# Start-up of the fields kernel: first weight loads moved to the sync queue, and the early weight-split schedule and first left-operand copies reordered

A Trainium2 kernel in raw Bass, reviewed for correctness before it was run.

## The reference

~~~python
import numpy as np
import jax
import jax.numpy as jnp
def _softmax(x, axis=-1):
    return jax.nn.softmax(x, axis=axis)
def _gelu(x):
    return jax.nn.gelu(x, approximate=True)
def _silu(x):
    return jax.nn.silu(x)
def _sigmoid(x):
    return jax.nn.sigmoid(x)
def _layernorm(x, axis=-1, eps=1e-05):
    m = jnp.mean(x, axis=axis, keepdims=True)
    v = jnp.var(x, axis=axis, keepdims=True)
    return (x - m) / jnp.sqrt(v + eps)
def _scatter_add(tgt, idx, src, axis=0):
    return tgt.at[idx].add(src)
def _segment_sum(src, seg, n):
    return jax.ops.segment_sum(src, seg, n)
kernel_name = 'mk_rec_standalone_d1_rec_r8_cf7125'
def setup_inputs(seed: int=0):
    np.random.seed(seed)
    _w = jnp.asarray
    def _rec_inputs():
        import jax
        import jax.numpy as jnp
        _rk = jax.random.key(seed)
        r_x = -0.000292821 + 1.00034 * jax.random.normal(jax.random.fold_in(_rk, 1), (2048, 32, 64), jnp.float32)
        return r_x
    r_x = _rec_inputs()
    def _L0_rec_setup():
        import itertools
        import jax, jax.numpy as jnp
        import numpy as np
        N_DIM = 32
        EMB = 64
        PAIRS = np.array(list(itertools.combinations(range(N_DIM), 2)))
        IDX_I = jnp.asarray(PAIRS[:, 0])
        IDX_J = jnp.asarray(PAIRS[:, 1])
        key = jax.random.key(seed)
        k1, k2 = jax.random.split(key)
        x = jax.random.normal(k1, (256, N_DIM, EMB), dtype=jnp.float32)
        W = jax.random.normal(k2, (len(PAIRS), EMB, EMB), dtype=jnp.float32) * (1.0 / np.sqrt(EMB))
        return {'x': x, 'W': W}
    _L0_rec_all = _L0_rec_setup()
    _L0_rec_in = {k: v for k, v in _L0_rec_all.items() if k in ('W',)}
    del _L0_rec_all
    return {'r_x': r_x, 'L0_rec_W': _L0_rec_in['W']}
def reference(r_x, L0_rec_W):
    import jax
    import jax.numpy as jnp
    def _L0_rec_ref(x, W):
        import itertools
        import jax, jax.numpy as jnp
        import numpy as np
        N_DIM = 32
        EMB = 64
        PAIRS = np.array(list(itertools.combinations(range(N_DIM), 2)))
        IDX_I = jnp.asarray(PAIRS[:, 0])
        IDX_J = jnp.asarray(PAIRS[:, 1])
        xi = x[:, IDX_I]
        xj = x[:, IDX_J]
        out = jnp.einsum('bpe,pfe->bpf', xi, W) * xj
        return out
    y = _L0_rec_ref(r_x, L0_rec_W)
    return y
_drawn_inputs = setup_inputs
def setup_inputs(seed=0):
    import zlib
    import numpy as np
    out = dict(_drawn_inputs(seed))
    spreads = {}
    factors = {}
    for name, (base, spread) in spreads.items():
        noise = np.random.default_rng([zlib.crc32(name.encode()), seed]).standard_normal(out[name].shape)
        drawn = base * np.exp(spread * noise) if base else spread * noise
        out[name] = jnp.asarray(drawn.astype(out[name].dtype))
    for name, factor in factors.items():
        out[name] = (out[name] * factor).astype(out[name].dtype)
    return out
~~~

## The kernel before

This version passed the check below.

~~~python
from contextlib import ExitStack
import concourse.bass as bass
from concourse import mybir
F32 = mybir.dt.float32
F32R = mybir.dt.float32r
ALU = mybir.AluOpType
P = 128
N = 32
E = 64
H = E
M = N // 2
PAIRS = N * (N - 1) // 2
BANK = 512 // E
STEP = 2 * BANK
PSLOTS = 3
CHUNKS = 16
CHUNK = PAIRS // CHUNKS
RING = 4
LOOP = RING * CHUNK
BLOCK = 16
BLOCKS = PAIRS // BLOCK
WBUFS = 3
GROUP = 4
GROUPS = N // GROUP
LEFTS = 8
AHEAD = 3
def first_pair(i):
    return i * (2 * N - i - 1) // 2
def plan():
    runs = []
    for i in range(N - 1):
        a, end = first_pair(i), first_pair(i + 1)
        while a < end:
            b = min(end, (a // LOOP + 1) * LOOP)
            parts = -(-(b - a) // STEP)
            size = -(-(b - a) // parts)
            b = min(b, a + size)
            runs.append((i, i + 1 + a - first_pair(i), b - a, a))
            a = b
    steps = []
    for k, r in enumerate(runs):
        rest = len(runs) - k
        joins = steps and sum(q[2] for q in steps[-1]) + r[2] <= STEP and r[3] % LOOP
        if joins and r[2] < BANK and len(steps) + rest > NSTEP:
            steps[-1].append(r)
        else:
            steps.append([r])
    return steps
NSTEP = 45
STEPS = plan()
assert len(STEPS) == NSTEP and NSTEP % PSLOTS == 0 and STEP * 4 > LOOP // 4
STEP_OF = [k for k, s in enumerate(STEPS) for r in s for _ in range(r[2])]
COUPLE_END = [STEP_OF[first_pair(2 * m + 2) - 1 if m < M - 1 else PAIRS - 1] for m in range(M)]
COUPLE_START = [STEP_OF[first_pair(2 * m)] for m in range(M)]
def flip_plan():
    plan, at = {}, -1
    for m in list(range(4, M)) + list(range(M, M + 4)):
        at += 2 if m < LEFTS else 1
        if m >= LEFTS:
            at = max(at, COUPLE_END[m - LEFTS] + 1)
        assert at < (NSTEP if m >= M else COUPLE_START[m] - 1)
        plan[at] = (m % M, m >= M)
    return plan
FLIPS = flip_plan()
def fields_kernel(nc, x, w, out):
    TILES = x.shape[0] // P
    assert TILES % 2 == 0 and TILES >= 4
    x_rows = x.rearrange("b n e -> b (n e)")
    out_rows = out.rearrange("b p f -> b (p f)")
    w_blocks = w.rearrange("k e n -> (k e) n")
    with ExitStack() as ctx:
        def sb(name, shape, dt=F32):
            return ctx.enter_context(nc.sbuf_tensor(name, shape, dt))
        def sem(name):
            return ctx.enter_context(nc.semaphore(name))
        w_parts = sb("w_parts", [P, PAIRS * E], F32R)
        w_raw = [sb(f"w_raw{k}", [P, BLOCK * E]) for k in range(WBUFS)]
        x_sb = [sb(f"x_sb{k}", [P, N * E]) for k in range(2)]
        x_high = [sb(f"x_high{k}", [P, GROUP * 2 * E], F32R) for k in range(2)]
        x_low = [sb(f"x_low{k}", [P, GROUP * 2 * E]) for k in range(2)]
        left = sb("left", [P, LEFTS, 4, P], F32R)
        staging = sb("staging", [P, LOOP * E])
        ident = sb("ident", [P, P])
        products = [ctx.enter_context(nc.psum_tensor(f"products{k}", [P, STEP * E], F32)) for k in range(PSLOTS)]
        flip_bank = [ctx.enter_context(nc.psum_tensor(f"flip_bank{k}", [P, 4, P], F32)) for k in range(2)]
        w_in = [sem(f"w_in{k}") for k in range(WBUFS)]
        w_high_set = sem("w_high_set")
        w_low_set = sem("w_low_set")
        x0_in = [sem(f"x0_in{k}") for k in range(2)]
        x_in = [sem(f"x_in{k}") for k in range(2)]
        ones_set = sem("ones_set")
        ident_set = sem("ident_set")
        x_high_set = sem("x_high_set")
        x_low_set = sem("x_low_set")
        flipped = sem("flipped")
        left_set = sem("left_set")
        multiplied = sem("multiplied")
        drained = sem("drained")
        stored = [sem(f"stored{k}") for k in range(RING)]
        block = ctx.enter_context(nc.Block())
        def each_tile(eng, tile):
            tile(0, 0, 0, True, False)
            with eng.Fori(0, TILES // 2 - 1) as i:
                tile(2 * i + 1, i, 1, False, False)
                tile(2 * i + 2, i + 1, 0, False, False)
            tile(TILES - 1, TILES // 2 - 1, 1, False, True)
        def blocks_for(k):
            def reach(k):
                r = STEPS[min(k, NSTEP - 1)][-1]
                return -(-(r[3] + r[2]) // BLOCK)
            return range(0 if k == 0 else reach(k - 1 + AHEAD), reach(k + AHEAD))
        def raw(n):
            own = slice(0, H) if n % 2 == 0 else slice(H, P)
            other = slice(H, P) if n % 2 == 0 else slice(0, H)
            return w_raw[n // 2 % WBUFS][own, :], own, other
        def load_w(g):
            n = min(P, BLOCKS * E - g * P)
            nc.gpsimd.dma_start(w_raw[g % WBUFS][0:n, :], w_blocks[g * P:g * P + n, :]).then_inc(w_in[g % WBUFS], 16)
        def cols(n):
            return slice(n * BLOCK * E, (n + 1) * BLOCK * E)
        def fields(buf, g):
            ap = x_sb[buf][:, g * GROUP * E:(g + 1) * GROUP * E]
            return bass.AP(ap.tensor, ap.offset, [list(ap.ap[0]), [E, GROUP], [0, 2], [1, E]])
        def twice(ap):
            return ap.rearrange("b (n d e) -> b n d e", d=2, e=E)
        def wait_x(eng, turn, buf, first):
            if first:
                eng.wait_ge(x0_in[0], 16)
                eng.wait_ge(x0_in[1], 16)
            else:
                eng.wait_ge(x_in[buf], 16 * (turn if buf == 0 else turn + 1))
        @block.sync
        def _(sp):
            part = GROUP * E
            sp.dma_start(x_sb[0][:, 0:part], x_rows[0:P, 0:part]).then_inc(x0_in[0], 16)
            sp.dma_start(x_sb[0][:, part:N * E], x_rows[0:P, part:N * E]).then_inc(x0_in[1], 16)
            def tile(t, turn, buf, first, last):
                for c in range(CHUNKS):
                    k = STEP_OF[(c + 1) * CHUNK - 1]
                    sp.wait_ge(drained, t * NSTEP + k + 1)
                    r = c % RING
                    sp.dma_start(out_rows[bass.ds(t * P, P), c * CHUNK * E:(c + 1) * CHUNK * E],
                                 staging[:, r * CHUNK * E:(r + 1) * CHUNK * E]).then_inc(stored[r], 16)
                    if c == 1 and not last:
                        sp.dma_start(x_sb[1 - buf][:, :],
                                     x_rows[bass.ds((t + 1) * P, P), :]).then_inc(x_in[1 - buf], 16)
            each_tile(sp, tile)
            for r in range(RING):
                sp.wait_ge(stored[r], 16 * TILES * (CHUNKS // RING))
        @block.gpsimd
        def _(pool):
            for g in range(WBUFS):
                load_w(g)
            nc.gpsimd.memset(ident[:], 1.0).then_inc(ones_set, 1)
            pool.wait_ge(ones_set, 1)
            nc.gpsimd.affine_select(out=ident[:], in_=ident[:], compare_op=ALU.is_equal, fill=0.0, base=0,
                                    pattern=[[-1, P]], channel_multiplier=1).then_inc(ident_set, 1)
            def low(t, buf, g):
                pool.wait_ge(x_high_set, t * GROUPS + g + 1)
                nc.gpsimd.tensor_tensor(twice(x_low[g % 2][:, :]), fields(buf, g),
                                        twice(x_high[g % 2][:, :].bitcast(F32)), ALU.subtract).then_inc(x_low_set, 1)
            for g in range(4):
                low(0, 0, g)
            def tile(t, turn, buf, first, last):
                for k in range(NSTEP):
                    if first:
                        for n in blocks_for(k):
                            if n % 2 == 1 and n // 2 + WBUFS < -(-BLOCKS // 2):
                                pool.wait_ge(w_low_set, n + 1)
                                load_w(n // 2 + WBUFS)
                    if k in FLIPS:
                        m, following = FLIPS[k]
                        if m % 2 == 1 and not (following and last):
                            g = m // 2 + 2 + following * GROUPS
                            if g < GROUPS or not last:
                                low(t + g // GROUPS, (buf + g // GROUPS) % 2, g % GROUPS)
            each_tile(pool, tile)
        @block.scalar
        def _(act):
            def high(t, buf, g):
                nc.scalar.copy(twice(x_high[g % 2][:, :]), fields(buf, g)).then_inc(x_high_set, 1)
            def copy_left(t, m):
                act.wait_ge(flipped, t * M + m + 1)
                nc.scalar.copy(left[:, m % LEFTS, :, :], flip_bank[m % 2][:, :, :]).then_inc(left_set, 1)
            def w_high(n):
                act.wait_ge(w_in[n // 2 % WBUFS], 16 * (n // 2 // WBUFS + 1))
                src, own, other = raw(n)
                nc.scalar.copy(w_parts[own, cols(n)], src).then_inc(w_high_set, 1)
            act.wait_ge(x0_in[0], 16)
            high(0, 0, 0)
            for n in blocks_for(0):
                if n < 2:
                    w_high(n)
            act.wait_ge(x0_in[1], 16)
            high(0, 0, 1)
            for m in range(4):
                copy_left(0, m)
                if m % 2 == 1:
                    high(0, 0, 2 + m // 2)
            for n in blocks_for(0):
                if n >= 2:
                    w_high(n)
            def tile(t, turn, buf, first, last):
                for k in range(NSTEP):
                    if first and k > 0:
                        for n in blocks_for(k):
                            w_high(n)
                    if k not in FLIPS:
                        continue
                    m, following = FLIPS[k]
                    if following and last:
                        continue
                    copy_left(t + following, m)
                    if m % 2 == 1:
                        g = m // 2 + 2
                        if g < GROUPS:
                            high(t + following, (buf + following) % 2, g)
                        elif g >= GROUPS and not last:
                            if g == GROUPS:
                                wait_x(act, (turn + 1) if buf == 1 else turn, 1 - buf, False)
                            high(t + 1, 1 - buf, g - GROUPS)
            each_tile(act, tile)
        @block.tensor
        def _(pe):
            def flip(t, m, begins=False):
                if m % 2 == 0:
                    pe.wait_ge(x_low_set, t * GROUPS + m // 2 + 1)
                if not (begins and m < 2):
                    pe.wait_ge(left_set, t * M + m - 1)
                g = m // 2
                for q in range(4):
                    part = (x_high if q < 2 else x_low)[g % 2]
                    a = (2 * (m % 2) + q % 2) * 2 * E
                    src = part[:, a:a + 2 * E]
                    done = nc.tensor.transpose(flip_bank[m % 2][:, q, :], src.bitcast(F32) if q < 2 else src, ident[:])
                done.then_inc(flipped, 1)
            pe.wait_ge(ident_set, 1)
            for m in range(4):
                flip(0, m, begins=True)
            def tile(t, turn, buf, first, last):
                couple = -1
                for k, runs in enumerate(STEPS):
                    if first:
                        end = runs[-1][3] + runs[-1][2]
                        pe.wait_ge(w_low_set, -(-end // BLOCK))
                    if not first or k >= PSLOTS:
                        pe.wait_ge(drained, t * NSTEP + k - PSLOTS + 1)
                    if runs[-1][0] // 2 > couple:
                        couple = runs[-1][0] // 2
                        pe.wait_ge(left_set, t * M + couple + 1)
                    place = 0
                    for i, j, n, pair in runs:
                        while n > 0:
                            cut = min(n, BANK - place % BANK)
                            for part in range(2):
                                done = nc.tensor.matmul(products[k % PSLOTS][:, place * E:(place + cut) * E],
                                                        left[:, i // 2 % LEFTS, 2 * part + i % 2, :],
                                                        w_parts[:, pair * E:(pair + cut) * E],
                                                        start=(part == 0), stop=(part == 1))
                            place, pair, n = place + cut, pair + cut, n - cut
                    done.then_inc(multiplied, 1)
                    if k in FLIPS:
                        m, following = FLIPS[k]
                        if not (following and last):
                            flip(t + following, m)
            each_tile(pe, tile)
        @block.vector
        def _(dve):
            def tile(t, turn, buf, first, last):
                wait_x(dve, turn, buf, first)
                fresh = 0
                for k, runs in enumerate(STEPS):
                    if first:
                        for n in blocks_for(k):
                            dve.wait_ge(w_high_set, n + 1)
                            src, own, other = raw(n)
                            nc.vector.tensor_tensor(w_parts[other, cols(n)], src,
                                                    w_parts[own, cols(n)].bitcast(F32),
                                                    ALU.subtract).then_inc(w_low_set, 1)
                    end = runs[-1][3] + runs[-1][2]
                    while fresh * CHUNK < end:
                        if not (first and fresh < RING):
                            dve.wait_ge(stored[fresh % RING], 16 * (t * (CHUNKS // RING) + fresh // RING))
                        fresh += 1
                    dve.wait_ge(multiplied, t * NSTEP + k + 1)
                    place = 0
                    for i, j, n, pair in runs:
                        at = pair % LOOP
                        done = nc.vector.tensor_tensor(staging[:, at * E:(at + n) * E],
                                                       products[k % PSLOTS][:, place * E:(place + n) * E],
                                                       x_sb[buf][:, j * E:(j + n) * E], ALU.mult)
                        place += n
                    done.then_inc(drained, 1)
            each_tile(dve, tile)
def kernel(r_x, L0_rec_W):
    import numpy as np
    import concourse.bacc as bacc
    from concourse.bass_utils import run_bass_kernel_spmd
    x = np.ascontiguousarray(r_x)
    w = np.asarray(L0_rec_W).reshape(BLOCKS, BLOCK, E, E).transpose(0, 3, 1, 2)
    w = np.ascontiguousarray(w.reshape(BLOCKS, E, BLOCK * E))
    nc = bacc.Bacc("TRN2", target_bir_lowering=False, num_devices=1)
    x_in = nc.dram_tensor("x", x.shape, F32, kind="ExternalInput")
    w_in = nc.dram_tensor("w", w.shape, F32, kind="ExternalInput")
    out = nc.dram_tensor("out", (x.shape[0], PAIRS, E), F32, kind="ExternalOutput")
    fields_kernel(nc, x_in.ap(), w_in.ap(), out.ap())
    r = run_bass_kernel_spmd(nc, [{"x": x, "w": w}], core_ids=[0])
    return r.results[0]["out"]
~~~

## The change

The change shortens the time before the first matmul. The first three weight groups are loaded from the sync queue, interleaved with the first x tile and counted on their own `first_w_in` semaphores, while gpsimd keeps the later groups on `w_in`. The weight look-ahead now ramps up, two blocks each at steps 0, 1 and 2, instead of splitting four blocks before step 0. The scalar engine copies the first flipped couple before it waits for the rest of x.

~~~diff
--- before.py
+++ after.py
@@ -82,8 +82,9 @@
         staging = sb("staging", [P, LOOP * E])
         ident = sb("ident", [P, P])
         products = [ctx.enter_context(nc.psum_tensor(f"products{k}", [P, STEP * E], F32)) for k in range(PSLOTS)]
         flip_bank = [ctx.enter_context(nc.psum_tensor(f"flip_bank{k}", [P, 4, P], F32)) for k in range(2)]
+        first_w_in = [sem(f"first_w_in{k}") for k in range(WBUFS)]
         w_in = [sem(f"w_in{k}") for k in range(WBUFS)]
         w_high_set = sem("w_high_set")
         w_low_set = sem("w_low_set")
         x0_in = [sem(f"x0_in{k}") for k in range(2)]
@@ -105,18 +106,18 @@
                 tile(2 * i + 2, i + 1, 0, False, False)
             tile(TILES - 1, TILES // 2 - 1, 1, False, True)
         def blocks_for(k):
             def reach(k):
-                r = STEPS[min(k, NSTEP - 1)][-1]
+                r = STEPS[min(k + AHEAD, 2 * k + 1, NSTEP - 1)][-1]
                 return -(-(r[3] + r[2]) // BLOCK)
-            return range(0 if k == 0 else reach(k - 1 + AHEAD), reach(k + AHEAD))
+            return range(0 if k == 0 else reach(k - 1), reach(k))
         def raw(n):
             own = slice(0, H) if n % 2 == 0 else slice(H, P)
             other = slice(H, P) if n % 2 == 0 else slice(0, H)
             return w_raw[n // 2 % WBUFS][own, :], own, other
-        def load_w(g):
+        def load_w(eng, g, arrived):
             n = min(P, BLOCKS * E - g * P)
-            nc.gpsimd.dma_start(w_raw[g % WBUFS][0:n, :], w_blocks[g * P:g * P + n, :]).then_inc(w_in[g % WBUFS], 16)
+            eng.dma_start(w_raw[g % WBUFS][0:n, :], w_blocks[g * P:g * P + n, :]).then_inc(arrived[g % WBUFS], 16)
         def cols(n):
             return slice(n * BLOCK * E, (n + 1) * BLOCK * E)
         def fields(buf, g):
             ap = x_sb[buf][:, g * GROUP * E:(g + 1) * GROUP * E]
@@ -132,9 +133,12 @@
         @block.sync
         def _(sp):
             part = GROUP * E
             sp.dma_start(x_sb[0][:, 0:part], x_rows[0:P, 0:part]).then_inc(x0_in[0], 16)
+            load_w(sp, 0, first_w_in)
             sp.dma_start(x_sb[0][:, part:N * E], x_rows[0:P, part:N * E]).then_inc(x0_in[1], 16)
+            for g in range(1, WBUFS):
+                load_w(sp, g, first_w_in)
             def tile(t, turn, buf, first, last):
                 for c in range(CHUNKS):
                     k = STEP_OF[(c + 1) * CHUNK - 1]
                     sp.wait_ge(drained, t * NSTEP + k + 1)
@@ -148,10 +152,8 @@
             for r in range(RING):
                 sp.wait_ge(stored[r], 16 * TILES * (CHUNKS // RING))
         @block.gpsimd
         def _(pool):
-            for g in range(WBUFS):
-                load_w(g)
             nc.gpsimd.memset(ident[:], 1.0).then_inc(ones_set, 1)
             pool.wait_ge(ones_set, 1)
             nc.gpsimd.affine_select(out=ident[:], in_=ident[:], compare_op=ALU.is_equal, fill=0.0, base=0,
                                     pattern=[[-1, P]], channel_multiplier=1).then_inc(ident_set, 1)
@@ -166,9 +168,9 @@
                     if first:
                         for n in blocks_for(k):
                             if n % 2 == 1 and n // 2 + WBUFS < -(-BLOCKS // 2):
                                 pool.wait_ge(w_low_set, n + 1)
-                                load_w(n // 2 + WBUFS)
+                                load_w(nc.gpsimd, n // 2 + WBUFS, w_in)
                     if k in FLIPS:
                         m, following = FLIPS[k]
                         if m % 2 == 1 and not (following and last):
                             g = m // 2 + 2 + following * GROUPS
@@ -182,25 +184,27 @@
             def copy_left(t, m):
                 act.wait_ge(flipped, t * M + m + 1)
                 nc.scalar.copy(left[:, m % LEFTS, :, :], flip_bank[m % 2][:, :, :]).then_inc(left_set, 1)
             def w_high(n):
-                act.wait_ge(w_in[n // 2 % WBUFS], 16 * (n // 2 // WBUFS + 1))
+                g = n // 2
+                if g < WBUFS:
+                    act.wait_ge(first_w_in[g], 16)
+                else:
+                    act.wait_ge(w_in[g % WBUFS], 16 * (g // WBUFS))
                 src, own, other = raw(n)
                 nc.scalar.copy(w_parts[own, cols(n)], src).then_inc(w_high_set, 1)
             act.wait_ge(x0_in[0], 16)
             high(0, 0, 0)
             for n in blocks_for(0):
-                if n < 2:
-                    w_high(n)
+                w_high(n)
+            copy_left(0, 0)
             act.wait_ge(x0_in[1], 16)
             high(0, 0, 1)
-            for m in range(4):
-                copy_left(0, m)
-                if m % 2 == 1:
-                    high(0, 0, 2 + m // 2)
-            for n in blocks_for(0):
-                if n >= 2:
-                    w_high(n)
+            copy_left(0, 1)
+            high(0, 0, 2)
+            copy_left(0, 2)
+            copy_left(0, 3)
+            high(0, 0, 3)
             def tile(t, turn, buf, first, last):
                 for k in range(NSTEP):
                     if first and k > 0:
                         for n in blocks_for(k):
~~~

## The check

The check is the build for the chip, then a run in the instruction-level simulator with its race detector on. The run must end, and the outputs must be finite and agree with the reference within bounds. The ways it can end:

A. it passes
B. a data race: two accesses to the same memory (SBUF, PSUM or DRAM) that nothing orders, a PSUM bank conflict among them
C. a semaphore race: a wait that different increments can meet, or an increment or clear that is not ordered with a wait and can change what the wait sees
D. deadlock or hang: instructions wait on each other for ever, whether the build finds the cycle, the simulator stops, or the run times out
E. NaN or inf turns up in an output or on the way
F. wrong values: finite, but they differ from the reference by more than the check allows
G. a read of memory that was never written or still holds another tile's data, or an access out of bounds
H. the build refuses the kernel: no space, an operand or instruction that the hardware rules do not allow, or a check of the builder such as low-precision accumulation
I. the chip stops the program with an error

## The review, before the run

**Schedule of weight blocks.** The first steps end at pairs 16, 31, 46, 61, 76, 90, 104, 118 and 124. `min(k + AHEAD, 2 * k + 1, NSTEP - 1)` picks steps 1, 3, 5, 6, 7 for k = 0..4, so `reach` gives 2, 4, 6, 7, 8. Hence `blocks_for` is {0,1}, {2,3}, {4,5}, {6}, {7}. From k = 3 on it equals the old schedule. The ranges abut and end at ceil(496/16) = 31, so every block is split exactly once.

PE needs `w_low_set` of at least 1, 2, 3, 4, 5, 6 at steps 0..5. DVE has produced 2, 4, 6 before its own `multiplied` wait at k = 0, 1, 2. No step waits for a block that DVE splits only after that step's product.

**`w_in` and `first_w_in` counts.** Groups 0–2 each have one sync DMA and only waits of 16 on a private semaphore. Group 3 is the first on `w_in[0]` and waits `16 * (3 // 3)` = 16; group 6 waits 32 and group 15 waits 80. Load 6 is issued after `w_low_set >= 8`. That implies ACT already passed the wait for group 3, so two increments never overlap on one semaphore. SP and gpsimd never share a counter.

**`w_raw` reuse.** gpsimd overwrites `w_raw[0]` with group 3 after `pool.wait_ge(w_low_set, n + 1)` with n = 1. DVE reached 2 only after `w_high_set >= 2`, and ACT only after `first_w_in[0]`. The sync DMA's write and the ACT and DVE reads are therefore ordered before the new write. The same chain covers groups 4 and 5 at pool k = 1 and 2.

**ACT prologue, the place of least trust.** `copy_left(0, 0)` now precedes `high(0, 0, 1)`. It waits for `flipped >= 1`, which needs `x_low_set >= 1`, `x_high_set >= 1` and `ident_set`. All are available after `high(0, 0, 0)`. Flip 1 uses the same group and skips the `left_set` wait because `begins and m < 2`.

Flip 2 needs `x_low_set >= 2` and `left_set >= 1`. ACT supplies `left_set`, and gpsimd supplies `x_low_set` after ACT's `high(0, 0, 1)`, without needing flip 2 first. `copy_left(0, 2)` and `copy_left(0, 3)` then wait for flips 2 and 3, whose `left_set` needs are 1 and 2. There is no cycle.

`high(0, 0, 2)` overwrites `x_high[0]` after `copy_left(0, 1)` saw `flipped >= 2`. Both flips of group 0 are done, and so is the pool's read, since PE waited for `x_low_set`. `high(0, 0, 3)` comes after `flipped >= 4`. `x_low` reuse follows through `x_high_set` 3 and 4.

**Into the tile.** The first flip in `FLIPS` is at step 1 (m = 4), the next at 3, 5, 7. At k = 1 ACT does `w_high` 2 and 3, then waits for `flipped >= 5`. PE reaches that flip with `w_low_set >= 2`, `x_low_set >= 3` and `left_set >= 3`, all from earlier work.

ACT's `w_high(6)` at k = 3 needs load 3. Pool issues it after its four prologue `low` calls and `w_low_set >= 2`, and ACT's prologue has satisfied both sides. `w_high(8)` at k = 6 needs load 4, issued after `w_low_set >= 4`, which DVE reaches at k = 1.

**Checked and safe.**
- The sync loads are F32 to F32 with 128 rows and no cast. The Trainium skill's "DMA: Bandwidth & Descriptors" ties casts to the gpsimd path, so plain loads on sync are legal.
- `high(0, 0, 0)` reads only columns 0–255, covered by `x0_in[0]`. Group 1 is read after `x0_in[1]`.
- PSUM is unchanged: three two-bank products and two one-bank flip tiles. Flip 2 still waits until bank 0 has been copied out.
- Three more semaphores bring the total to about 25.
- Numerics are unchanged, since the same high and low parts land in the same columns of `w_parts`.
- Later tiles skip the weight code, and their waits are untouched.

Chances: A 94%, B 1.5%, C 1%, D 1.5%, E 0.3%, F 0.5%, G 0.5%, H 0.5%, I 0.2%.

Forecast: A

## The result

The version passed the check.

## Which parts matter

Each of these was run through the same check:

- the change without its part at lines 186 to 202 (from `act.wait_ge(w_in[n // 2 % WBUFS], 16 * (n // 2 // WBUFS + 1))`) of the kernel before: deadlocked ("DeadlockException: Deadlock detected! / simulate(): machine quiescent with 32 timeline(s) still parked — deadlock: /   core 0 I-2530: parked on SemWait { wait: SyncWait { sync_type: semaphore, id: 106, ant_name: Some("w_high_set"), wait_mode: sem_ge_imm, wait_value: Some(1), wait_reg: None }, receive_overhead_ns: 7 }")

## Why

The version passed, so every new ordering held in the run. One further run, the change without its part at lines 186 to 202, deadlocked. That part holds two things: the new test in `w_high` and the new order of ACT's prologue.

**The weight counts.** Groups 0, 1 and 2 are now loaded by SP and counted on `first_w_in`. On `w_in[0]` the first increment therefore comes from gpsimd's load of group 3. The test `act.wait_ge(first_w_in[g], 16)` for `g < WBUFS`, and `16 * (g // WBUFS)` otherwise, matches this. Group 3 waits for 16, group 6 for 32, and group 15 for 80 after the five loads 3, 6, 9, 12 and 15.

**The run with the part left out.** ACT's prologue comes first: after `high(0, 0, 0)` it calls `w_high(0)`, which waits on `w_in[0]` for 16. The holder is `load_w(nc.gpsimd, n // 2 + WBUFS, w_in)` with n = 1. It sits in gpsimd's tile loop, after the four prologue `low` calls and after `pool.wait_ge(w_low_set, n + 1)`, which asks for 2.

`low(0, 0, 1)` needs `x_high_set` at 2, and that increment lies behind ACT's parked wait. `w_low_set` comes from DVE, whose first weight wait is `dve.wait_ge(w_high_set, n + 1)` with n = 0. That is the wait in the tool text, `w_high_set` with value 1. The message prints only this one of 32 parked timelines; the rest of the cycle is read from the code. The old prologue order does not supply the missing increment, so the old wait is enough to explain the deadlock.

**ACT's new prologue order.** `copy_left(0, 0)` needs flip 0, which needs only group 0 of x and the identity. Both exist without `high(0, 0, 1)`. Flip 2 needs `x_low_set` at 2, so moving `copy_left(0, 2)` above `high(0, 0, 1)` would close a cycle (not run). `high(0, 0, 2)` stays behind `copy_left(0, 1)`. Placed earlier, it could overwrite `x_high[0]` while flip 1 still reads it (not run).

**The look-ahead.** `min(k + AHEAD, 2 * k + 1, NSTEP - 1)` gives blocks {0,1}, {2,3}, {4,5}, {6}, {7} for k = 0 to 4. PE needs `w_low_set` at 1 to 6 for steps 0 to 5. DVE has made 2, 4 and 6 before it waits for the products of steps 0, 1 and 2. ACT, DVE and gpsimd all iterate `blocks_for(k)`, so their schedules agree. A bound that covered only step k - 1 would leave DVE waiting for a product whose weights it had not yet split (not run).

**Reuse of `w_raw`.** gpsimd refills a buffer only after `w_low_set` shows that DVE has split both of its blocks. DVE's wait on `w_high_set` puts ACT's read before that, and ACT's wait puts the SP load before both.

**What is not settled.** The new prologue order was not separated from the new wait. The look-ahead was not removed on its own. Sharing `w_in` between SP and gpsimd was not run either, so no run shows that separate semaphores are necessary. No timing is shown, so the gain at start-up is unproved.

## On a chip

The pass does not show that the first matmul starts sooner on a chip: the Trainium skill's "DMA: Bandwidth & Descriptors" says that DMAs from sync and gpsimd run on the same 16 engines and interleave, so the move adds no bandwidth. The same page gives sync the shorter time to the first byte, about 0.6 µs against about 1 µs, so a gain is possible but not shown. The waits for the full count of 16 on each first load follow that page's rule for landed data. No chip run or timing is shown.

## The review in hindsight

The forecast of a pass was right. The step that decided it was the count: "Group 3 is the first on `w_in[0]` and waits `16 * (3 // 3)` = 16". The run with the part left out bears on exactly this. With the old wait, `w_high(0)` asks for an increment that comes first from group 3's load, and that load stands behind work that depends on `w_high(0)`.

The review also worked out the look-ahead from the real step ends and compared it with PE's needs, which closed another route to a deadlock.

The runs do not judge the ranking. The review called the ACT prologue "the place of least trust". Traced back through the code, the printed wait on `w_high_set` leads to the count, while the prologue order by itself was never tested. The review could have said that the wait in `w_high` and the move of the loads must change together.

## What to carry to other kernels

When some loads move to another queue with its own semaphores, recount every wait on the old semaphore from its first remaining increment. Then check that this increment does not stand behind the waiter: here the run that kept the old wait, together with the old prologue order, deadlocked, and by the code the old wait is enough to explain it. The parked wait that a tool prints may be a follower, so trace back from it to the wait whose increment was moved away. As the DMA page asks, wait for the full 16 and keep loads that are in flight together on separate semaphores.
